# A change to a kernel

A Trainium2 kernel in Tile for eight cores. Each change is traced through the code before it is run; then its result is given, and at the end why.

## The inputs

From the reference program:

~~~python
kernel_name = 'mk_xattn_ffn_d1_seqx_r2_95a615'
~~~

The reference program's inputs, by name, type and shape, before any split over the cores:

~~~text
x: bfloat16 [1, 4096, 512]
ctx_1024: bfloat16 [1, 3202, 512]
L0_xattn_Wq: bfloat16 [512, 512]
L0_xattn_bq: bfloat16 [512]
L0_xattn_Wk: bfloat16 [512, 512]
L0_xattn_bk: bfloat16 [512]
L0_xattn_Wv: bfloat16 [512, 512]
L0_xattn_bv: bfloat16 [512]
L0_xattn_Wo: bfloat16 [512, 512]
L0_xattn_bo: bfloat16 [512]
L0_ffn_W_enc: bfloat16 [512, 1024]
L0_ffn_b_enc: bfloat16 [1024]
L0_ffn_W_s2c: bfloat16 [1024, 64]
L0_ffn_b_s2c: bfloat16 [64]
L0_ffn_Wr: bfloat16 [64, 8]
L0_ffn_br: bfloat16 [8]
L0_ffn_W1: bfloat16 [8, 64, 512]
L0_ffn_b1: bfloat16 [8, 512]
L0_ffn_W2: bfloat16 [8, 512, 64]
L0_ffn_b2: bfloat16 [8, 64]
L0_ffn_W_c2s: bfloat16 [64, 1024]
L0_ffn_b_c2s: bfloat16 [1024]
L0_ffn_W_dec: bfloat16 [1024, 512]
L0_ffn_b_dec: bfloat16 [512]
L0_ffn_ln_g: bfloat16 [512]
L0_ffn_ln_b: bfloat16 [512]
~~~

## The kernel

This version passes the check below. Lines that stand in the diff are not repeated here, as marked.

~~~python
from concourse import mybir, bass
from concourse.masks import make_identity
BF = mybir.dt.bfloat16
F32 = mybir.dt.float32
ALU = mybir.AluOpType
ACTF = mybir.ActivationFunctionType
AX = mybir.AxisListType
SCALE = 32.0 ** -0.5
EPS = 1e-5
SH0, SH1, SH2 = 25.0, 38.0, 52.0
def input_shard_spec():
    return {}
def kernel(tc, ins, outs):
    nc = tc.nc
    out = outs[0]
    x, ctx = ins["x"], ins["ctx_1024"]
    W = {k.split("_", 2)[2]: ins[k] for k in ins if k.startswith("L0_")}
    with (
        tc.sbuf_pool(name="cst", bufs=1) as cst,
        tc.sbuf_pool(name="wk", bufs=2) as wk,
        tc.sbuf_pool(name="wf", bufs=1) as wf,
        tc.sbuf_pool(name="big", bufs=3) as big,
        tc.sbuf_pool(name="pp", bufs=4) as pp,
        tc.psum_pool(name="pS", bufs=3) as pS,
        tc.psum_pool(name="pX", bufs=1) as pX,
        tc.psum_pool(name="pO", bufs=1) as pO,
    ):
# ... lines 28 to 115 stand in the diff
    V.memset(ones25[:], 0.0)
    V.memset(ones25[0:2, :], 1.0)
# ... lines 118 to 148 stand in the diff
    KT25 = mk("KT25", [128, 128])
    KT24 = mk("KT24", [128, 8, 16])
    V25 = mk("V25", [128, 64])
    V.memset(KT25[:], 0.0)
    V.memset(V25[:], 0.0)
    OR = [mk(f"OR{t}", [128, 4, 128]) for t in range(4)]
    LR = [mk(f"LR{t}", [128, 2, 128], F32) for t in range(4)]
    GT = [mk(f"GT{t}", [128, 8, 512]) for t in range(4)]
    shared = [t_[:] for t_ in (*QT, *KT, *VT, V25r, *OR, *LR, *GT)]
    def ln_stats(src, nm):
        st = wk.tile([128, 6], F32, name="st", tag="st")
        V.bn_stats(st[:], src)
        mv = wk.tile([128, 2], F32, name="mv", tag="mv" + nm)
        V.bn_aggr(mv[:], st[:])
        ve = wk.tile([128, 1], F32, name="ve", tag="ve")
        V.tensor_scalar(ve[:], mv[:, 1:2], EPS, None, ALU.add)
# ... lines 165 to 176 stand in the diff
            sem_i[0] += 1
            tot = 0
            for o, i, pat, kind in items:
# ... lines 180 to 232 stand in the diff
                return KT25[p, :]
            if j == 24:
                return KT24[p].rearrange("p R k -> p (R k)")
            return KT[j // 8][p, j % 8, :]
        def vlhs(j, h):
            f = slice(32 * h, 32 * h + 32)
            if j == 25:
                return V25[:, f]
# ... lines 241 to 250 stand in the diff
                n = 256 - c0
                for par in range(2):
                    for h in range(2):
                        v = 2 * par + h
                        T.matmul(S[par][:, h, o0:o0 + n], lhsT=klhs(j, v), rhs=Qf[32 * v:32 * v + 32, q0 + c0:q0 + 256],
                                 start=True, stop=True, skip_group_check=True)
            for par in range(2):
                if b == 0 and chunks[0][0] == 0:
                    A.activation(P[:, par, :, 0:64], S[par][:, :, 0:64], ACTF.Exp, bias=-SH0, scale=SCALE)
# ... lines 260 to 270 stand in the diff
                n = 256 - c0
                st = first and ci == 0
                sp = last and ci == len(chunks) - 1
                on = ones25 if j == 25 else ones
                for q in range(4):
# ... lines 276 to 413 stand in the diff
            ot = wf.tile([128, 512], BF, name="ot", tag="ot")
# ... lines 415 to 452 stand in the diff
~~~

## The check

Each version is built for the chip and then run in the instruction-level simulator with its race detector on. The run must end, and the outputs must be finite and agree with the reference within bounds. A version can fail by a data race, a semaphore race, a deadlock, NaN or inf, wrong values, a read of memory that it has not written, or a refusal by the build. The simulator fills memory that was never written with NaN and refuses most reads of bytes that still belong to an earlier tile. Tile gives a tile its slot at its first write; tiles of one tag take their slots in the order in which the code first writes them, while other ready work may be reordered; a deadlock over slots is found when the kernel is built.

## Change 1, to the kernel above

~~~diff
--- before.py
+++ after.py
@@ -28,88 +28,57 @@
         build(tc, nc, out, x, ctx, W, cst, wk, wf, big, pp, pS, pX, pO)
 def build(tc, nc, out, x, ctx, W, cst, wk, wf, big, pp, pS, pX, pO):
     V, A, G, T = nc.vector, nc.scalar, nc.gpsimd, nc.tensor
-    pid = nc.sync.partition_id()
+    MT = mybir.EngineType
     def mk(name, shape, dt=BF):
         return cst.tile(shape, dt, name=name)
     ident = mk("ident", [128, 128])
-    make_identity(nc, ident[:])
+    wn = {}
+    WT = {n: mk(f"{n}T", [128, 4, 512]) for n in ("Wk", "Wq", "Wv", "Wo")}
+    def load_w(n, eng):
+        wn[n] = big.tile([128, 4, 512], BF, name=f"{n}n", tag="big")
+        eng.dma_start(out=wn[n][:], in_=W[n].rearrange("(m p) i -> p m i", p=128))
+    load_w("Wk", nc.scalar)
+    load_w("Wq", nc.scalar)
+    pid = nc.sync.partition_id()
     xt = [mk(f"xt{t}", [128, 512]) for t in range(4)]
     ct = [mk(f"ct{t}", [128, 512]) for t in range(4)]
-    wn = {}
     def load_x(t):
-        src = x[0, bass.ds(1024 * t + 128 * pid, 128), :].rearrange("(i two) f -> two i f", two=2)
-        for par in range(2):
-            nc.sync.dma_start(out=xt[t][64 * par:64 * par + 64, :], in_=src[par])
+        for b2 in range(2):
+            nc.sync.dma_start(out=xt[t][64 * b2:64 * b2 + 64, :], in_=x[0, bass.ds(1024 * t + 512 * b2 + 64 * pid, 64), :])
     def load_c(t):
         if t < 3:
             nc.sync.dma_start(out=ct[t][:], in_=ctx[0, bass.ds(1024 * t + 128 * pid, 128), :])
         else:
             nc.sync.dma_start(out=ct[3][0:16, :], in_=ctx[0, bass.ds(3072 + 16 * pid, 16), :])
             nc.sync.dma_start(out=ct[3][16:18, :], in_=ctx[0, 3200:3202, :])
-    def load_w(n, eng):
-        wn[n] = big.tile([128, 4, 512], BF, name=f"{n}n", tag="big")
-        if n in ("Wq", "Wk"):
-            src = W[n].rearrange("(S m c) i -> S c m i", m=4, c=16)
-            for s in range(8):
-                eng.dma_start(out=wn[n][16 * s:16 * s + 16, :, :], in_=src[s])
-        else:
-            eng.dma_start(out=wn[n][:], in_=W[n].rearrange("(m p) i -> p m i", p=128))
+    def row1(ap):
+        return ap.rearrange("(o n) -> o n", o=1)
+    def bcast(t_, ap, n):
+        nc.sync.dma_start(out=t_[:], in_=row1(ap[:]).broadcast_to([128, n]))
+    load_c(0)
     load_x(0)
-    load_c(0)
-    load_w("Wk", nc.scalar)
-    load_w("Wq", nc.sync)
-    load_w("Wv", nc.scalar)
-    bqT = mk("bqT", [128, 4])
-    bkT = mk("bkT", [128, 4])
-    for n, t_ in (("bq", bqT), ("bk", bkT)):
-        src = W[n].rearrange("(S m c) -> S c m", m=4, c=16)
-        for s in range(8):
-            nc.sync.dma_start(out=t_[16 * s:16 * s + 16, :], in_=src[s], allow_slow_non_contiguous=True)
-    def bcast(name, ap, n):
-        t_ = mk(name, [128, n])
-        nc.sync.dma_start(out=t_[:], in_=ap[:].rearrange("(o n) -> o n", o=1).broadcast_to([128, n]))
-        return t_
-    bvb = bcast("bvb", W["bv"], 512)
+    e0 = mk("e0", [128, 512])
+    V.memset(e0[:], 0.0)
+    wrm = pO.tile([128, 512], F32, name="wrm", tag="o")
+    for i in range(8):
+        T.matmul(wrm[:], lhsT=e0[:, 0:128], rhs=e0[:], start=True, stop=True)
+    V.memset(e0[0:1, 0:128], 1.0)
+    one1 = mk("one1", [128, 1])
+    V.memset(one1[:], 1.0)
+    A.activation(one1[:], one1[:], ACTF.Exp, bias=-1.0)
+    brow = {}
+    for n in ("bk", "bq"):
+        brow[n] = mk(n + "r", [128, 512])
+        G.memset(brow[n][:], 0.0)
+    ident_build(nc, ident)
+    for n in ("bk", "bq"):
+        nc.sync.dma_start(out=brow[n][0:1, :], in_=row1(W[n][:]))
+    load_w("Wv", nc.sync)
+    bvb = mk("bvb", [128, 512])
+    bcast(bvb, W["bv"], 512)
+    load_c(1)
     load_x(1)
-    load_c(1)
-    bob = bcast("bob", W["bo"], 512)
-    load_w("Wo", nc.sync)
-    wenc = mk("wenc", [128, 4, 1024])
-    nc.sync.dma_start(out=wenc[:], in_=W["W_enc"].rearrange("(k p) n -> p k n", p=128))
-    ws2c = mk("ws2c", [128, 8, 64])
-    nc.sync.dma_start(out=ws2c[:], in_=W["W_s2c"].rearrange("(k p) n -> p k n", p=128))
-    w1a = mk("w1a", [65, 8, 512])
-    nc.sync.dma_start(out=w1a[0:64], in_=W["W1"].rearrange("e m n -> m e n"))
-    nc.sync.dma_start(out=w1a[64:65], in_=W["b1"].rearrange("(o e) n -> o e n", o=1))
-    w2 = mk("w2", [128, 8, 4, 64])
-    for e in range(8):
-        nc.sync.dma_start(out=w2[:, e], in_=W["W2"][e].rearrange("(k p) n -> p k n", p=128))
-    wc2s = mk("wc2s", [65, 1024])
-    nc.sync.dma_start(out=wc2s[0:64], in_=W["W_c2s"][:, :])
-    nc.sync.dma_start(out=wc2s[64:65], in_=W["b_c2s"][:].rearrange("(o n) -> o n", o=1))
-    wdec = mk("wdec", [128, 8, 512])
-    nc.sync.dma_start(out=wdec[:], in_=W["W_dec"].rearrange("(k p) n -> p k n", p=128))
-    wra = mk("wra", [65, 8])
-    nc.sync.dma_start(out=wra[0:64], in_=W["Wr"][:, :])
-    nc.sync.dma_start(out=wra[64:65], in_=W["br"][:].rearrange("(o n) -> o n", o=1))
-    bs2c = mk("bs2c", [64, 1])
-    nc.sync.dma_start(out=bs2c[:], in_=W["b_s2c"][:].rearrange("(n o) -> n o", o=1), allow_slow_non_contiguous=True)
-    bs2cf = mk("bs2cf", [64, 1], F32)
-    V.tensor_copy(bs2cf[:], bs2c[:])
-    gb = bcast("gb", W["ln_g"], 512)
-    lbb = bcast("lbb", W["ln_b"], 512)
-    rows = {}
-    for n, ap, ln in (("benc", W["b_enc"][:], 1024), ("b2r", W["b2"].rearrange("e m -> (e m)"), 512), ("bdec", W["b_dec"][:], 512)):
-        t_ = mk(n, [128, ln])
-        G.memset(t_[:], 0.0)
-        nc.sync.dma_start(out=t_[0:1, :], in_=ap.rearrange("(o n) -> o n", o=1))
-        rows[n] = t_
-    for t in (2, 3):
-        load_x(t)
-        load_c(t)
-    e0 = mk("e0", [128, 128])
-    V.memset(e0[:], 0.0)
-    V.memset(e0[0:1, :], 1.0)
+    wo_n = None
     ones = mk("ones", [128, 32])
     V.memset(ones[:], 1.0)
     ones25 = mk("ones25", [128, 32])
@@ -118,31 +87,82 @@
     nhalf = mk("nhalf", [128, 1], F32)
     V.memset(nhalf[:], -0.5)
     stat = mk("stat", [128, 4], F32)
-    WT = {n: mk(f"{n}T", [128, 4, 512]) for n in ("Wq", "Wk", "Wv", "Wo")}
+    msk = mk("msk", [128, 2, 64])
+    G.memset(msk[:], 1.0)
+    G.affine_select(msk[:].rearrange("p a (R i) -> p a R i", R=2), msk[:].rearrange("p a (R i) -> p a R i", R=2),
+                    pattern=[[32, 2], [64, 2], [1, 32]], compare_op=ALU.is_ge, fill=0.0, base=0, channel_multiplier=-1)
+    wenc = mk("wenc", [128, 4, 1024])
+    ws2c = mk("ws2c", [128, 8, 64])
+    w1a = mk("w1a", [65, 8, 512])
+    w2 = mk("w2", [128, 32, 64])
+    wc2s = mk("wc2s", [65, 1024])
+    wdec = mk("wdec", [128, 8, 512])
+    wra = mk("wra", [65, 8])
+    bs2c = mk("bs2c", [64, 1])
+    bs2cf = mk("bs2cf", [64, 1], F32)
+    bob, gb, lbb = mk("bob", [128, 512]), mk("gb", [128, 512]), mk("lbb", [128, 512])
+    rows = {n: mk(n, [128, ln]) for n, ln in (("benc", 1024), ("b2r", 512), ("bdec", 512))}
+    gate_t = mk("gate_t", [128, 8])
+    def late_loads():
+        for t_ in rows.values():
+            G.memset(t_[:], 0.0)
+        sy = nc.sync
+        load_w("Wo", sy)
+        sy.dma_start(out=wenc[:], in_=W["W_enc"].rearrange("(k p) n -> p k n", p=128))
+        load_c(2)
+        load_x(2)
+        sy.dma_start(out=rows["benc"][0:1, :], in_=row1(W["b_enc"][:]))
+        sy.dma_start(out=ws2c[:], in_=W["W_s2c"].rearrange("(k p) n -> p k n", p=128))
+        sy.dma_start(out=bs2c[:], in_=W["b_s2c"][:].rearrange("(n o) -> n o", o=1), allow_slow_non_contiguous=True)
+        bcast(bob, W["bo"], 512)
+        sy.dma_start(out=wra[0:64], in_=W["Wr"][:, :])
+        sy.dma_start(out=wra[64:65], in_=row1(W["br"][:]))
+        sy.dma_start(out=w1a[0:64], in_=W["W1"].rearrange("e m n -> m e n"))
+        sy.dma_start(out=w1a[64:65], in_=W["b1"].rearrange("(o e) n -> o e n", o=1))
+        sy.dma_start(out=w2[:], in_=W["W2"].rearrange("e (k p) n -> p (e k) n", p=128))
+        sy.dma_start(out=rows["b2r"][0:1, :], in_=row1(W["b2"].rearrange("e m -> (e m)")))
+        sy.dma_start(out=wc2s[0:64], in_=W["W_c2s"][:, :])
+        sy.dma_start(out=wc2s[64:65], in_=row1(W["b_c2s"][:]))
+        sy.dma_start(out=wdec[:], in_=W["W_dec"].rearrange("(k p) n -> p k n", p=128))
+        sy.dma_start(out=rows["bdec"][0:1, :], in_=row1(W["b_dec"][:]))
+        bcast(gb, W["ln_g"], 512)
+        bcast(lbb, W["ln_b"], 512)
+        load_x(3)
+        load_c(3)
     evc = [0]
-    def evac_copy(o, i):
-        evc[0] += 1
-        if evc[0] % 2:
-            V.tensor_copy(o, i)
-        else:
-            A.activation(o, i, ACTF.Copy)
-    def wtrans(n):
+    def wtrans(n, eng=None):
         if n == "Wo":
             wop = big.tile([128, 4, 512], BF, name="wop", tag="big")
             for m in range(4):
                 G.tensor_copy(wop[:, m, :].rearrange("p (a R c) -> p R a c", a=4, R=8),
                               wn[n][:, m, :].rearrange("p (R a c) -> p R a c", R=8, a=4))
+            yield
         for k in range(4):
-            ps = pS.tile([128, 512], BF, name="ps_wt", tag="S")
+            if n == "Wo":
+                ps = pO.tile([128, 512], BF, name="ps_wt", tag="o")
+            else:
+                ps = pS.tile([128, 512], BF, name="ps_wt", tag="S")
             for m in range(4):
-                if n == "Wo":
-                    src = wop[:, m, 128 * k:128 * k + 128]
-                else:
-                    src = wn[n][:, m, 128 * k:128 * k + 128]
-                T.transpose(ps[:, 128 * m:128 * m + 128], src, ident[:])
-            evac_copy(WT[n][:, k, :], ps[:])
-            yield
-    QT = [mk(f"QT{t}", [128, 8, 64]) for t in range(4)]
+                src = wop if n == "Wo" else wn[n]
+                T.transpose(ps[:, 128 * m:128 * m + 128], src[:, m, 128 * k:128 * k + 128], ident[:])
+            o, i = WT[n][:, k, :], ps[:]
+            if n in ("Wq", "Wk"):
+                o = o.rearrange("p (m S c) -> p S m c", m=4, S=8)
+                i = i.rearrange("p (S m c) -> p S m c", m=4, S=8)
+            if n != "Wo" and k % 2:
+                A.activation(o, i, ACTF.Copy)
+            else:
+                V.tensor_copy(o, i)
+            yield
+    bT = {n: mk(n + "T", [128, 4], F32) for n in ("bk", "bq")}
+    def bias_t(n):
+        bp = mk(n + "p", [128, 512])
+        V.tensor_copy(bp[:].rearrange("p (m S c) -> p S m c", m=4, S=8), brow[n][:].rearrange("p (S m c) -> p S m c", m=4, S=8))
+        ps = pO.tile([128, 4], F32, name="ps_b", tag="o")
+        for m in range(4):
+            T.matmul(ps[:, m:m + 1], lhsT=bp[:, 128 * m:128 * m + 128], rhs=e0[:, 0:1], start=(m == 0), stop=(m == 3), skip_group_check=True)
+        V.tensor_copy(bT[n][:], ps[:])
+    QT = [mk(f"QT{t}", [128, 2, 8, 32]) for t in range(4)]
     KT = [mk(f"KT{t}", [128, 8, 128 if t < 3 else 18]) for t in range(4)]
     VT = [mk(f"VT{t}", [128, 8, 64]) for t in range(3)] + [mk("VT3", [128, 64])]
     V25r = mk("V25r", [2, 8, 64])
@@ -165,12 +185,12 @@
         rs = wk.tile([128, 1], F32, name="rs", tag="rs" + nm)
         G.tensor_tensor(rs[:], ve[:], nhalf[:], ALU.pow)
         return mv, rs
-    def transp(src, n, dst):
-        ps = pO.tile([128, 4, 128], BF, name="ps_t", tag="o")
+    def transp(src, n, dst, pool, tag):
+        ps = pool.tile([128, 4, 128], BF, name="ps_t", tag=tag)
         for k in range(4):
             T.transpose(ps[:, k, 0:n], src[0:n, 128 * k:128 * k + 128], ident[0:n, 0:n])
         V.tensor_copy(dst[:, :, 0:n], ps[:, :, 0:n])
-    with tc.collective(replica_groups=[list(range(8))], shared_outs=shared, sems=14) as cc:
+    with tc.collective(replica_groups=[list(range(8))], shared_outs=shared, sems=16) as cc:
         sem_i = [0]
         def exchange(items):
             sem = cc.sems[sem_i[0]]
@@ -180,53 +200,76 @@
                 sz = {"sizes": {"a": 4, "c": 16}} if "(a c) (S f)" in pat else {}
                 tot += cc.remote_dma_broadcast_einops(o, i, remote_sem=sem, **{kind: pat}, **sz)
             cc.wait_inc(sem, tot, acquire=[it[0] for it in items])
-        def qkv(t):
-            nk = 128 if t < 3 else 18
-            cT = wk.tile([128, 4, 128], BF, name="cT", tag="cT")
-            transp(ct[t], nk, cT)
-            yield
-            ks = wk.tile([128, 4, 128], BF, name="ks", tag="ks")
-            ps = pO.tile([128, 4, 128], F32, name="ps_k", tag="o")
-            for m in range(4):
+        PQ = "R (S c) a f -> S (a c) R f"
+        class Qkv:
+            def __init__(self, t):
+                self.t, self.nk = t, (128 if t < 3 else 18)
+                self.early = t == 0
+            def ps(self, shape, dt, nm):
+                if self.early:
+                    return pS.tile(shape, dt, name=nm, tag="S")
+                return pO.tile(shape, dt, name=nm, tag="o")
+            def c_t(self):
+                self.cT = wk.tile([128, 4, 128], BF, name="cT", tag="cT")
+                transp(ct[self.t], self.nk, self.cT, pO, "o")
+            def k_mm(self):
+                nk = self.nk
+                self.ks = wk.tile([128, 4, 128], BF, name="ks", tag="ks")
+                ps = self.ps([128, 4, 128], F32, "ps_k")
+                for m in range(4):
+                    for k in range(4):
+                        T.matmul(ps[:, m, 0:nk], lhsT=WT["Wk"][:, k, 128 * m:128 * m + 128], rhs=self.cT[:, k, 0:nk],
+                                 start=(m == 0 and k == 0), stop=(m == 3 and k == 3), skip_group_check=True)
+                V.tensor_tensor(self.ks[:, :, 0:nk], ps[:, :, 0:nk], bT["bk"][:].unsqueeze(2).broadcast_to([128, 4, nk]), ALU.add)
+            def ln(self):
+                t = self.t
+                mv, rs = ln_stats(xt[t][:], "q")
+                self.xn = wk.tile([128, 512], BF, name="xn", tag="xn")
+                V.tensor_scalar(self.xn[:], xt[t][:], mv[:, 0:1], rs[:], ALU.subtract, ALU.mult)
+            def x_t(self):
+                self.xT = wk.tile([128, 4, 128], BF, name="xT", tag="xT")
+                transp(self.xn, 128, self.xT, pO, "o")
+            def q_mm(self):
+                self.qs = wk.tile([128, 4, 128], BF, name="qs", tag="qs")
+                ps = self.ps([128, 4, 128], F32, "ps_q")
+                for m in range(4):
+                    for k in range(4):
+                        T.matmul(ps[:, m, :], lhsT=WT["Wq"][:, k, 128 * m:128 * m + 128], rhs=self.xT[:, k, :],
+                                 start=(m == 0 and k == 0), stop=(m == 3 and k == 3), skip_group_check=True)
+                V.tensor_tensor(self.qs[:], ps[:], bT["bq"][:].unsqueeze(2).broadcast_to([128, 4, 128]), ALU.add)
+            def v_mm(self):
+                nk = self.nk
+                self.vs = wk.tile([128, 512], BF, name="vs", tag="vs")
+                ps = self.ps([128, 512], F32, "ps_v")
                 for k in range(4):
-                    T.matmul(ps[:, m, 0:nk], lhsT=WT["Wk"][:, k, 128 * m:128 * m + 128], rhs=cT[:, k, 0:nk],
-                             start=(m == 0 and k == 0), stop=(m == 3 and k == 3), skip_group_check=True)
-            V.tensor_tensor(ks[:, :, 0:nk], ps[:, :, 0:nk], bkT[:].unsqueeze(2).broadcast_to([128, 4, nk]), ALU.add)
-            yield
-            mv, rs = ln_stats(xt[t][:], "q")
-            xn = wk.tile([128, 512], BF, name="xn", tag="xn")
-            V.tensor_scalar(xn[:], xt[t][:], mv[:, 0:1], rs[:], ALU.subtract, ALU.mult)
-            xT = wk.tile([128, 4, 128], BF, name="xT", tag="xT")
-            transp(xn, 128, xT)
-            yield
-            qs = wk.tile([128, 4, 128], BF, name="qs", tag="qs")
-            ps = pO.tile([128, 4, 128], F32, name="ps_q", tag="o")
-            for m in range(4):
-                for k in range(4):
-                    T.matmul(ps[:, m, :], lhsT=WT["Wq"][:, k, 128 * m:128 * m + 128], rhs=xT[:, k, :],
-                             start=(m == 0 and k == 0), stop=(m == 3 and k == 3), skip_group_check=True)
-            V.tensor_tensor(qs[:], ps[:], bqT[:].unsqueeze(2).broadcast_to([128, 4, 128]), ALU.add)
-            yield
-            vs = wk.tile([128, 512], BF, name="vs", tag="vs")
-            ps = pO.tile([128, 512], F32, name="ps_v", tag="o")
-            for k in range(4):
-                T.matmul(ps[0:nk, :], lhsT=cT[:, k, 0:nk], rhs=WT["Wv"][:, k, :], start=(k == 0), stop=(k == 3))
-            V.tensor_tensor(vs[0:nk, :], ps[0:nk, :], bvb[0:nk, :], ALU.add)
-            yield
-            PQ = "R (S c) a f -> S (a c) R f"
-            items = [(QT[t][64 * par:64 * par + 64], qs[:, :, 64 * par:64 * par + 64], PQ, "rearrange") for par in range(2)]
-            items += [(KT[t][64 * par:64 * par + 64], ks[:, :, 0:nk], PQ, "rearrange") for par in range(2)]
-            if t < 3:
-                items.append((VT[t][:], vs[:], "R p (S f) -> S p R f", "rearrange"))
-            else:
-                items.append((VT[3][:], vs[0:16, :], "R p (S f) -> S (R p) f", "rearrange"))
-                items.append((V25r[:], vs[16:18, :], "R p (S f) -> S p R f", "rearrange"))
-            exchange(items)
-            if t == 3:
-                V.tensor_copy(KT24[:], KT[3][:, :, 0:16])
-                V.tensor_copy(KT25[:, 0:2], KT[3][:, 0, 16:18])
-                V.tensor_copy(V25[0:2, :], V25r[:, 0, :])
-            yield
+                    T.matmul(ps[0:nk, :], lhsT=self.cT[:, k, 0:nk], rhs=WT["Wv"][:, k, :], start=(k == 0), stop=(k == 3))
+                V.tensor_tensor(self.vs[0:nk, :], ps[0:nk, :], bvb[0:nk, :], ALU.add)
+            def q_items(self):
+                t = self.t
+                return [(QT[t][64 * par:64 * par + 64, b], self.qs[:, :, 64 * b + 32 * par:64 * b + 32 * par + 32], PQ, "rearrange")
+                        for b in range(2) for par in range(2)]
+            def k_items(self):
+                t = self.t
+                return [(KT[t][64 * par:64 * par + 64], self.ks[:, :, 0:self.nk], PQ, "rearrange") for par in range(2)]
+            def v_items(self):
+                t = self.t
+                if t < 3:
+                    return [(VT[t][:], self.vs[:], "R p (S f) -> S p R f", "rearrange")]
+                return [(VT[3][:], self.vs[0:16, :], "R p (S f) -> S (R p) f", "rearrange"),
+                        (V25r[:], self.vs[16:18, :], "R p (S f) -> S p R f", "rearrange")]
+            def steps(self):
+                self.c_t()
+                self.ln()
+                yield
+                self.k_mm()
+                yield
+                self.x_t()
+                yield
+                self.q_mm()
+                yield
+                self.v_mm()
+                exchange(self.k_items() + self.q_items() + self.v_items())
+                yield
         def klhs(j, v):
             p = slice(32 * v, 32 * v + 32)
             if j == 25:
@@ -241,10 +284,14 @@
             if j == 24:
                 return VT[3][:, f]
             return VT[j // 8][:, j % 8, f]
+        def prep24():
+            V.tensor_copy(KT24[:], KT[3][:, :, 0:16])
+            V.tensor_copy(KT25[:, 0:2], KT[3][:, 0, 16:18])
+            V.tensor_copy(V25[0:2, :], V25r[:, 0, :])
         def qk_exp(b, chunks):
             t, q0 = b // 2, 256 * (b % 2)
             P = pp.tile([128, 2, 2, 512], BF, name="P", tag="P")
-            Qf = QT[t][:].rearrange("p R i -> p (R i)")
+            Qf = QT[t][:].rearrange("p b R i -> p (b R i)")
             S = [pS.tile([128, 2, 512], F32, name=f"S{par}", tag="S") for par in range(2)]
             ncol = chunks[-1][2] + 256 - chunks[-1][1]
             for j, c0, o0, _m in chunks:
@@ -260,11 +307,9 @@
                     A.activation(P[:, par, :, 64:ncol], S[par][:, :, 64:ncol], ACTF.Exp, bias=-SH1, scale=SCALE)
                 else:
                     A.activation(P[:, par, :, 0:ncol], S[par][:, :, 0:ncol], ACTF.Exp, bias=-(SH1 if b == 0 else SH2), scale=SCALE)
-            for j, c0, o0, msk in chunks:
-                if msk:
-                    for par in range(2):
-                        G.affine_select(P[:, par, :, o0:o0 + 64], P[:, par, :, o0:o0 + 64], pattern=[[0, 2], [2, 64]],
-                                        compare_op=ALU.is_ge, fill=0.0, base=par, channel_multiplier=-1)
+            for j, c0, o0, m_ in chunks:
+                if m_:
+                    V.tensor_tensor(P[:, :, :, o0:o0 + 64], P[:, :, :, o0:o0 + 64], msk[:].unsqueeze(2).broadcast_to([128, 2, 2, 64]), ALU.mult)
             return P
         def av(XY, P, chunks, first, last):
             for ci, (j, c0, o0, _m) in enumerate(chunks):
@@ -276,138 +321,151 @@
                     h = q % 2
                     T.matmul(XY[32 * q:32 * q + 32, :, c0:256], lhsT=(vlhs(j, h) if q < 2 else on[:]),
                              rhs=P[:, :, h, o0:o0 + n], start=st, stop=sp, skip_group_check=True)
-        def attention(t):
-            os_ = wk.tile([64, 8, 2, 64], BF, name="os", tag="os")
-            ls_ = wk.tile([128, 8, 2, 64], F32, name="ls", tag="ls")
-            for b in (2 * t, 2 * t + 1):
-                XY = pX.tile([128, 2, 256], F32, name="XY", tag="XY")
-                groups = []
-                nf = min(4 * b, 24)
-                for j in range(0, nf, 2):
-                    groups.append([(j, 0, 0, False), (j + 1, 0, 256, False)])
-                if b < 6:
-                    groups.append([(4 * b, 0, 0, True), (4 * b + 1, 64, 256, True), (4 * b + 3, 192, 448, True)])
-                    groups.append([(4 * b + 2, 128, 0, True)])
-                elif b == 6:
-                    groups.append([(24, 0, 0, True), (25, 64, 256, True)])
-                else:
-                    groups.append([(24, 0, 0, False), (25, 0, 256, False)])
-                prev = None
-                for gi, ch in enumerate(groups):
-                    P = qk_exp(b, ch)
-                    if prev is not None:
-                        av(XY, prev[0], prev[1], prev[2] == 0, False)
-                    prev = (P, ch, gi)
-                    yield
-                av(XY, prev[0], prev[1], prev[2] == 0, True)
-                s0 = 4 * (b % 2)
-                V.tensor_copy(os_[:, s0:s0 + 4], XY[0:64].rearrange("p a (s i) -> p s a i", s=4))
-                V.tensor_copy(ls_[64:128, s0:s0 + 4], XY[64:128].rearrange("p a (s i) -> p s a i", s=4))
-                yield
-            items = [(OR[t][:], os_[:].rearrange("p s a i -> p (s a i)"), "R (a c) (S f) -> S (R c) a f", "rearrange")]
-            for h in range(2):
-                items.append((LR[t][:, h, :], ls_[64 + 32 * h:64 + 32 * h + 16].rearrange("p s a i -> p (s a i)"),
-                              "R c (S f) -> S (R c) f", "rearrange"))
-            exchange(items)
-            yield
-        def ffn(t):
+        def groups_of(b):
+            groups = []
+            nf = min(4 * b, 24)
+            for j in range(0, nf, 2):
+                groups.append([(j, 0, 0, False), (j + 1, 0, 256, False)])
+            if b < 6:
+                groups.append([(4 * b, 0, 0, True), (4 * b + 1, 64, 256, True), (4 * b + 3, 192, 448, True)])
+                groups.append([(4 * b + 2, 128, 0, True)])
+            elif b == 6:
+                groups.append([(24, 0, 0, True), (25, 64, 256, True)])
+            else:
+                groups.append([(24, 0, 0, False), (25, 0, 256, False)])
+            return groups
+        bufs = {}
+        def evac(b, XY):
+            t, b2 = b // 2, b % 2
+            if b2 == 0:
+                bufs[t] = (wk.tile([64, 8, 2, 2, 32], BF, name="os", tag="os"), wk.tile([128, 8, 2, 2, 32], F32, name="ls", tag="ls"))
+            os_, ls_ = bufs[t]
+            V.tensor_copy(os_[:, :, b2], XY[0:64].rearrange("p a (s i) -> p s a i", s=8))
+            V.tensor_copy(ls_[64:128, :, b2], XY[64:128].rearrange("p a (s i) -> p s a i", s=8))
+            if b2 == 1:
+                items = [(OR[t][:], os_[:].rearrange("p s b a i -> p (s b a i)"), "R (a c) (S f) -> S (R c) a f", "rearrange")]
+                for h in range(2):
+                    items.append((LR[t][:, h, :], ls_[64 + 32 * h:64 + 32 * h + 16].rearrange("p s b a i -> p (s b a i)"),
+                                  "R c (S f) -> S (R c) f", "rearrange"))
+                exchange(items)
+        def ffn(t, tail=False):
+            pcnt = [0]
+            def ps1(shape, dt, nm):
+                if tail:
+                    return pS.tile(shape, dt, name=nm, tag="S")
+                return pO.tile(shape, dt, name=nm, tag="o")
             xb = wf.tile([128, 512], F32, name="xb", tag="xb")
             G.tensor_tensor(xb[:], xt[t][:], bob[:], ALU.add)
             rl = wf.tile([128, 2, 128], F32, name="rl", tag="rl")
-            V.reciprocal(rl[:], LR[t][:])
             on = wf.tile([128, 4, 128], BF, name="on", tag="on")
             for h in range(2):
+                V.reciprocal(rl[:, h], LR[t][:, h])
                 V.tensor_tensor(on[:, 2 * h:2 * h + 2], OR[t][:, 2 * h:2 * h + 2], rl[:, h, :].unsqueeze(1).broadcast_to([128, 2, 128]), ALU.mult)
-            jk = wf.tile([128, 256], F32, name="jk", tag="jk")
-            V.scalar_tensor_tensor(jk[:], LR[t][:].rearrange("p a f -> p (a f)"), 1e-5, rl[:].rearrange("p a f -> p (a f)"),
-                                   ALU.mult, ALU.add, accum_out=stat[:, t:t + 1])
-            yield
-            ps = pO.tile([128, 512], F32, name="ps_o", tag="o")
+                if not tail:
+                    yield
+            ps = ps1([128, 512], F32, "ps_o")
             for k in range(4):
                 T.matmul(ps[:], lhsT=on[:, k, :], rhs=WT["Wo"][:, k, :], start=(k == 0), stop=(k == 3))
             x1 = wf.tile([128, 512], F32, name="x1", tag="x1")
             V.tensor_tensor(x1[:], ps[:], xb[:], ALU.add)
-            yield
             mv, rs = ln_stats(x1[:], "f")
             xn = wf.tile([128, 512], BF, name="xn2", tag="xn2")
             V.tensor_scalar(xn[:], x1[:], mv[:, 0:1], rs[:], ALU.subtract, ALU.mult)
             G.tensor_tensor(x1[:], x1[:], lbb[:], ALU.add)
+            yield
+            jk = wf.tile([128, 256], F32, name="jk", tag="jk")
+            V.scalar_tensor_tensor(jk[:], LR[t][:].rearrange("p a f -> p (a f)"), 1e-5, rl[:].rearrange("p a f -> p (a f)"),
+                                   ALU.mult, ALU.add, accum_out=stat[:, t:t + 1])
+            yield
             xT = wf.tile([128, 4, 128], BF, name="xT2", tag="xT2")
-            transp(xn, 128, xT)
-            yield
-            def sigm(ps, nm):
-                th = wf.tile([128, 8, 128], BF, name="th", tag="th")
+            transp(xn, 128, xT, pS if tail else pO, "S" if tail else "o")
+            yield
+            def sigm(ps, sg, hf):
+                th = wf.tile([128, 4, 128], BF, name="th", tag="th")
                 A.activation(th[:], ps[:], ACTF.Tanh, scale=0.5)
-                sg = wf.tile([128, 8, 128], BF, name="sg", tag="sg" + nm)
-                V.tensor_scalar(sg[:], th[:], 0.5, 0.5, ALU.mult, ALU.add)
-                return sg
-            ps = pS.tile([128, 8, 128], F32, name="ps_e", tag="S")
-            for m in range(8):
-                for k in range(4):
-                    T.matmul(ps[:, m, :], lhsT=wenc[:, k, 128 * m:128 * m + 128], rhs=xT[:, k, :],
-                             start=(m % 4 == 0 and k == 0), stop=False, skip_group_check=True)
-                T.matmul(ps[:, m, :], lhsT=rows["benc"][:, 128 * m:128 * m + 128], rhs=e0[:], start=False, stop=(m % 4 == 3), skip_group_check=True)
-            sg = sigm(ps, "e")
-            yield
-            ps = pO.tile([64, 128], F32, name="ps_s", tag="o")
+                V.tensor_scalar(sg[:, 4 * hf:4 * hf + 4], th[:], 0.5, 0.5, ALU.mult, ALU.add)
+            sg = wf.tile([128, 8, 128], BF, name="sge", tag="sge")
+            for hf in range(2):
+                ps = ps1([128, 4, 128], F32, "ps_e")
+                for m4 in range(4):
+                    m = 4 * hf + m4
+                    for k in range(4):
+                        T.matmul(ps[:, m4, :], lhsT=wenc[:, k, 128 * m:128 * m + 128], rhs=xT[:, k, :],
+                                 start=(m4 == 0 and k == 0), stop=False, skip_group_check=True)
+                    T.matmul(ps[:, m4, :], lhsT=rows["benc"][:, 128 * m:128 * m + 128], rhs=e0[:, 0:128], start=False, stop=(m4 == 3), skip_group_check=True)
+                sigm(ps, sg, hf)
+                yield
+            ps = ps1([64, 128], F32, "ps_s")
             for m in range(8):
                 T.matmul(ps[:], lhsT=ws2c[:, m, :], rhs=sg[:, m, :], start=(m == 0), stop=(m == 7))
             ca = wf.tile([65, 128], BF, name="ca", tag="ca")
             V.memset(ca[64:65, :], 1.0)
             V.tensor_scalar(ca[0:64, :], ps[:], bs2cf[:], None, ALU.add)
             yield
-            pr = pO.tile([128, 8], F32, name="ps_r", tag="o")
+            pr = ps1([128, 8], F32, "ps_r")
             T.matmul(pr[:], lhsT=ca[:], rhs=wra[:], start=True, stop=True)
             lg = wf.tile([128, 8], F32, name="lg", tag="lg")
             V.tensor_copy(lg[:], pr[:])
+            hs = big.tile([128, 8, 512], BF, name="hs", tag="big")
+            def w1(e):
+                ph = ps1([128, 4, 128], F32, "ps_h")
+                for m in range(4):
+                    T.matmul(ph[:, m, :], lhsT=w1a[:, e, 128 * m:128 * m + 128], rhs=ca[:],
+                             start=(m == 0), stop=(m == 3), skip_group_check=True)
+                if tail and e % 2:
+                    A.activation(hs[:, e, :], ph[:].rearrange("p m f -> p (m f)"), ACTF.Relu)
+                else:
+                    V.tensor_scalar(hs[:, e, :], ph[:].rearrange("p m f -> p (m f)"), 0.0, None, ALU.max)
+            w1(0)
             m8 = wf.tile([128, 8], F32, name="m8", tag="m8")
             V.max(m8[:], lg[:])
             ex = wf.tile([128, 8], F32, name="ex", tag="ex")
             V.tensor_scalar(ex[:], lg[:], m8[:, 0:1], None, ALU.subtract)
             A.activation(ex[:], ex[:], ACTF.Exp)
+            yield
+            w1(1)
             g8 = wf.tile([128, 8], F32, name="g8", tag="g8")
             sm = wf.tile([128, 1], F32, name="sm", tag="sm")
             V.scalar_tensor_tensor(g8[:], lg[:], m8[:, 1:2], ex[:], ALU.is_ge, ALU.mult, accum_out=sm[:])
             V.reciprocal(sm[:], sm[:])
             V.tensor_scalar(g8[:], g8[:], sm[:], None, ALU.mult)
             yield
-            hs = big.tile([128, 8, 512], BF, name="hs", tag="big")
-            for e2 in range(4):
-                ph = pS.tile([128, 2, 512], F32, name="ps_h", tag="S")
-                for q in range(2):
-                    for m in range(4):
-                        T.matmul(ph[:, q, 128 * m:128 * m + 128], lhsT=w1a[:, 2 * e2 + q, 128 * m:128 * m + 128], rhs=ca[:],
-                                 start=(m == 0), stop=(m == 3), skip_group_check=True)
-                V.tensor_scalar(hs[:, 2 * e2:2 * e2 + 2, :], ph[:], 0.0, None, ALU.max)
-                yield
-            py = pO.tile([128, 8, 64], F32, name="ps_y", tag="o")
-            T.matmul(py[:], lhsT=e0[:], rhs=rows["b2r"][:], start=True, stop=False, skip_group_check=True)
+            for e in range(2, 8):
+                w1(e)
+                yield
+            py = ps1([128, 8, 64], F32, "ps_y")
+            T.matmul(py[:], lhsT=e0[:, 0:128], rhs=rows["b2r"][:], start=True, stop=False, skip_group_check=True)
             for e in range(8):
                 for m in range(4):
-                    T.matmul(py[:, e, :], lhsT=hs[:, e, 128 * m:128 * m + 128], rhs=w2[:, e, m, :],
+                    T.matmul(py[:, e, :], lhsT=hs[:, e, 128 * m:128 * m + 128], rhs=w2[:, 4 * e + m, :],
                              start=False, stop=(e == 7 and m == 3), skip_group_check=True)
-                if e == 3:
-                    yield
+                if e in (2, 5):
+                    yield True
             yg = wf.tile([128, 8, 64], BF, name="yg", tag="yg")
             V.tensor_tensor(yg[:], py[:], g8[:].unsqueeze(2).broadcast_to([128, 8, 64]), ALU.mult)
             yield
-            pe_ = pO.tile([64, 128], F32, name="ps_eo", tag="o")
+            pe_ = ps1([64, 128], F32, "ps_eo")
             for e in range(8):
                 T.matmul(pe_[:], lhsT=yg[:, e, :], rhs=ident[:], start=(e == 0), stop=(e == 7))
             ea = wf.tile([65, 128], BF, name="ea", tag="ea")
             V.memset(ea[64:65, :], 1.0)
             V.tensor_copy(ea[0:64, :], pe_[:])
             yield
-            ps = pS.tile([128, 8, 128], F32, name="ps_c", tag="S")
-            for m in range(8):
-                T.matmul(ps[:, m, :], lhsT=wc2s[:, 128 * m:128 * m + 128], rhs=ea[:],
-                         start=(m % 4 == 0), stop=(m % 4 == 3), skip_group_check=True)
-            sg = sigm(ps, "c")
-            yield
-            pd = pO.tile([128, 512], F32, name="ps_d", tag="o")
-            T.matmul(pd[:], lhsT=e0[:], rhs=rows["bdec"][:], start=True, stop=False)
+            sg = wf.tile([128, 8, 128], BF, name="sgc", tag="sgc")
+            for hf in range(2):
+                ps = ps1([128, 4, 128], F32, "ps_c")
+                for m4 in range(4):
+                    m = 4 * hf + m4
+                    T.matmul(ps[:, m4, :], lhsT=wc2s[:, 128 * m:128 * m + 128], rhs=ea[:],
+                             start=(m4 == 0), stop=(m4 == 3), skip_group_check=True)
+                sigm(ps, sg, hf)
+                yield
+            pd = ps1([128, 512], F32, "ps_d")
+            T.matmul(pd[:], lhsT=e0[:, 0:128], rhs=rows["bdec"][:], start=True, stop=False)
             for m in range(8):
                 T.matmul(pd[:], lhsT=sg[:, m, :], rhs=wdec[:, m, :], start=False, stop=(m == 7))
+                if m == 3:
+                    yield True
             mv, rs = ln_stats(pd[:], "d")
             dg = wf.tile([128, 512], F32, name="dg", tag="dg")
             V.scalar_tensor_tensor(dg[:], pd[:], mv[:, 0:1], gb[:], ALU.subtract, ALU.mult)
@@ -415,38 +473,94 @@
             V.scalar_tensor_tensor(ot[:], dg[:], rs[:], x1[:], ALU.mult, ALU.add)
             yield
             exchange([(GT[t][:], ot[:], "R p f -> S p R f", "repeat")])
-            dst = out[0, 1024 * t:1024 * t + 1024, :].rearrange("(r i two) f -> two i r f", r=8, two=2)
-            for par in range(2):
-                nc.sync.dma_start(out=dst[par], in_=GT[t][64 * par:64 * par + 64])
+            for b2 in range(2):
+                r0 = 1024 * t + 512 * b2
+                nc.sync.dma_start(out=out[0, r0:r0 + 512, :].rearrange("(R r) f -> r R f", R=8), in_=GT[t][64 * b2:64 * b2 + 64])
             yield
         def run(g):
             for _ in g:
                 pass
-        def interleave(main, n_main, sides):
-            side = [s for s in sides]
-            acc = 0.0
-            total = sum(n for _, n in side)
-            def nxt():
-                while side:
-                    try:
-                        next(side[0][0])
-                        return
-                    except StopIteration:
-                        side.pop(0)
-            for _ in main:
-                acc += total / n_main
-                while acc >= 1.0:
-                    acc -= 1.0
-                    nxt()
-            while side:
-                nxt()
-        run(wtrans("Wk"))
-        run(wtrans("Wq"))
-        run(wtrans("Wv"))
-        run(qkv(0))
-        NF, NQ = 17, 7
-        interleave(attention(0), 8, [(qkv(1), NQ), (wtrans("Wo"), 4)])
-        interleave(attention(1), 16, [(qkv(2), NQ), (ffn(0), NF)])
-        interleave(attention(2), 24, [(qkv(3), NQ), (ffn(1), NF)])
-        interleave(attention(3), 29, [(ffn(2), NF)])
-        run(ffn(3))
+        with tc.manual_schedule(engines={MT.PE, MT.Activation, MT.DVE, MT.Pool}):
+            q0 = Qkv(0)
+            run(wtrans("Wk"))
+            q0.c_t()
+            bias_t("bk")
+            q0.k_mm()
+            exchange(q0.k_items())
+            q0.ln()
+            run(wtrans("Wq"))
+            q0.x_t()
+            bias_t("bq")
+            q0.q_mm()
+            exchange(q0.q_items())
+            run(wtrans("Wv"))
+            q0.v_mm()
+            exchange(q0.v_items())
+            V.tensor_copy(wenc[0:1, 0, 0:8], q0.vs[0:1, 0:8])
+            late_loads()
+            slots = [(b, gi, ch) for b in range(8) for gi, ch in enumerate(groups_of(b))]
+            first_slot = {}
+            for i, (b, gi, ch) in enumerate(slots):
+                if gi == 0:
+                    first_slot[b] = i
+            NS = len(slots)
+            D = 3
+            jobs = [
+                [Qkv(1).steps(), 5, 0, first_slot[2] - 2, 0.0],
+                [wtrans("Wo"), 5, 4, first_slot[2] + 2, 0.0],
+                [Qkv(2).steps(), 5, first_slot[2], first_slot[4] - 5, 0.0],
+                [ffn(0), 25, first_slot[2] + D, first_slot[4] + 6, 0.0],
+                [Qkv(3).steps(), 5, first_slot[4], first_slot[6] - 8, 0.0],
+                [ffn(1), 25, first_slot[4] + D, first_slot[6] + 3, 0.0],
+                [ffn(2), 25, first_slot[6] + D, NS - 1, 0.0],
+            ]
+            held = [None]
+            def side(i):
+                for job in jobs:
+                    if job[1] > 0 and i >= job[2]:
+                        job[4] += job[1] / max(job[3] - i, 1)
+                while True:
+                    if held[0] is not None:
+                        job = held[0]
+                        if job[4] < 1.0:
+                            return
+                    else:
+                        ready = [jb for jb in jobs if jb[4] >= 1.0 and jb[1] > 0]
+                        if not ready:
+                            return
+                        job = ready[0]
+                    job[4] -= 1.0
+                    r = next(job[0], "end")
+                    job[1] = 0 if r == "end" else max(job[1] - 1, 1)
+                    held[0] = job if r is True else None
+                    yield
+            prev = None
+            XYs = {}
+            for i, (b, gi, ch) in enumerate(slots):
+                if b == 6 and gi == 0:
+                    prep24()
+                if gi == 0:
+                    XYs[b] = None
+                P = qk_exp(b, ch)
+                sd = side(i)
+                next(sd, None)
+                if prev is not None:
+                    pb, pgi, pch, pP, pl = prev
+                    if pgi == 0:
+                        XYs[pb] = pX.tile([128, 2, 256], F32, name="XY", tag="XY")
+                    av(XYs[pb], pP, pch, pgi == 0, pl)
+                    if pl:
+                        evac(pb, XYs[pb])
+                run(sd)
+                if i == 2:
+                    V.tensor_copy(bs2cf[:], bs2c[:])
+                last = i + 1 == NS or slots[i + 1][0] != b
+                prev = (b, gi, ch, P, last)
+            for job in jobs:
+                run(job[0])
+            pb, pgi, pch, pP, pl = prev
+            av(XYs[pb], pP, pch, False, True)
+            evac(pb, XYs[pb])
+            run(ffn(3, True))
+def ident_build(nc, ident):
+    make_identity(nc, ident[:])
~~~

### Trace

1. Hunks in order.
- Setup: `load_w` loads plain row blocks, `load_x` takes 64-row pieces, and `e0` grows to [128, 512]. New are the warm-up `wrm` (tag "o"), `one1`, `brow` and `ident_build`.
- `msk` and `late_loads` appear. `wtrans` now permutes columns for Wq and Wk, `bias_t` is new, and `QT` becomes [128, 2, 8, 32].
- `transp` takes a pool; `sems=16`; class `Qkv` replaces `qkv`.
- `prep24` is new, and a multiply by `msk` replaces `affine_select` on P.
- `evac` and `bufs` are new. `ffn` uses pO, or pS when `tail`.
- `tc.manual_schedule` covers four engines, with a job scheduler.

2. Weight layout. `wn[p, m, i]` is W[128m+p, i], so the transposed `ps` has W's row number as its column. The evacuation writes column 16-blocks (m S c) from (S m c): WT column 128m+16S+c holds W row 64S+16m+c. `k_mm` slice m then gives partition 16S+c, and `PQ` sends (a c) of core S as its 64 channels. `bias_t` permutes `brow` the same way. `e0` is zero except row 0, columns 0..127, so `rhs=e0[:, 0:1]` selects row 0. Only m=0 has start; per the Trainium skill's PSUM page that clears the bank's bits, and m=1..3 overwrite their own columns. The layout matches.

3. Are the query order and mask consistent? `xt[t]` row 64·b2+r is global 1024t+512·b2+64·pid+r. `q_items` puts columns 64b+32par+i into `QT[t][64*par.., b]`, so in block b column 32R+i is query 512b+64R+32par+i. For diagonal key block 4b+r, key 512b+128r+p, c0=64r gives R=2r+R'. The allowed condition is 64R'+32par+i ≥ p, exactly `pattern=[[32, 2], [64, 2], [1, 32]]`, multiplier -1. For b=6, block 24 starts at key 3072 and the two keys of 25 at 3200, where c0=64 fits.
`evac` splits 256 as s=8, i=32 and fills `os_[:, :, b2]` as s, a, i. The flat f is 64b+32a+i, the owner's local row. The output uses 64R+r, and `GT` holds R on its middle dim. These agree.

4. Could the multiply turn an overflow into NaN, where `affine_select` wrote 0? It needs Exp to overflow on a masked entry: a scaled score above about 113 under SH0, 126 under SH1, 140 under SH2. The shifts were chosen to keep unmasked sums in range, and masked scores come from the same projections. Such a score is not expected; the inputs are left out, so a small doubt stays.

5. Scheduler, first trips. Group counts are 2, 4, 6, 8, 10, 12, 13, 13, so `first_slot` is 0, 2, 6, 12, 20, 30, 42, 55 and NS=68.
`Qkv(1)`, deadline 4: credits 1.25, 1.58, 2.08, 1.08 run steps 1; 2; 3 and 4; 5 at i=0..3. Its exchange is traced at i=3 and `QT[1]` is first read at i=6.
Wo, 5 steps: i=4, 5, two at 6, and 7; `ffn(0)` starts at 9.
`Qkv(2)` has deadline 15: at i=14 the credit added equals the remaining steps, so it ends there, before block 4 at i=20. `Qkv(3)` likewise ends at 33, before `prep24` at 42.

6. Does `held` delay one of these? Only `yield True` sets it, first at an ffn's step 17. `ffn(1)` begins at 23 near 1.14 steps per slot and is near step 12 at i=33. It does not block `Qkv(3)` there. While held, no other job runs, so `py` or `pd` alone has the single "o" slot; main work uses only pS and pX.

7. Do the single-buffer wf tags deadlock when ffn jobs overlap? The ffn yields count 2+1+1+1+2+1+1+1+6+2+1+1+2+1+1+1=25, matching the constant. `ffn(1)` takes steps 1 and 2 at i=23 and 24, writing xb, rl and on, whose earlier readers are `ffn(0)`'s steps 1 to 4. Its `x1` comes in step 3 at i=25. At i=25 `ffn(0)` has credit for all its remaining steps and stands earlier in `jobs`, so its `ot` reads the old `x1` first. `ffn(2)` starts at 45, after `ffn(1)`'s last step at 44. Every slot's last reader precedes the next first write in code order.

8. Tag "big", three slots: Wk, Wq, Wv, then Wo (after `run(wtrans("Wk"))`), wop after Wq, and hs0 after Wv. hs1 follows Wo's last copy, hs2 follows wop's transposes, and hs3 follows hs0. Each release is earlier in the code. XY, with one slot, is evacuated before the next `pX.tile`. The order is acyclic.

9. Exchanges: q0 has 3, later Qkv 3, `evac` 4, outputs 4, in all 14 of 16 semaphores; each has its own. `evac(1)` runs at i=6, `evac(3)` at 20 and `evac(5)` at 42, ahead of starts 9, 23 and 45. Each send precedes its wait, in the same order on all cores.

10. New reads. The `wenc` corner is written from `vs`, and the DMA then overwrites it; both write one tile. `rows` get memset before row 0 lands. `bs2cf` is copied at i=2, after its load is traced and before any ffn. `w2` merges e (stride 32768) and k (4 × 8192), a legal merge, and is read at 4e+m. `gate_t` is never accessed. Pool operands are all in SBUF.

11. SBUF bytes per partition, small tiles rounded to 32.
- cst: 68,512 through the weights, rows and biases (ident 256, WT 16,384, xt/ct 8,192, e0 1,024, brow 2,048, the rest as shaped); bp 2,048, QT 4,096, KT 6,432, VT 3,200, V25r 1,024, KT25/KT24/V25 640, OR and LR 8,192, GT 32,768. Total 126,912.
- wk 2 × 12,544 = 25,088; big 24,576; pp 16,384; wf 19,104.

The sum is 212,064, against about 208 KiB = 212,992 on the SBUF page. It fits by less than 1,000 bytes, `th` having been halved. Hidden constants of the builder could eat into that margin. PSUM: pS 3×2, pX 1 and pO 1 make 8 banks, with no tile above two.

12. Weighing: no ordering, indexing or slot fault was found. The tight space is the main doubt (a build refusal), then the masked overflow. The riskiest new access is block 2's read of `QT[1]`, closed by `exchange(self.k_items() + self.q_items() + self.v_items())` at i=3. The forecast is a pass.

Verdict before the run: it passes the check (chance of passing: 73 in 100).

### Result

The version passed the check.

## Why change 1 passed

A near version deadlocked:

~~~text
concourse.bass_interp.DeadlockException: Deadlock detected!
Tile ps_k_1450 (needed by I-1451, InstMatmult from kernel.py::221) is waiting for a slot of tag 'o' of pool 'pO' (bufs=1); all of that tag's slots are held by ps_d_1435.
If the tiles on a line above must be live at the same time, raise bufs= for their tag or give some of them another tag.
Core 0, ins I-1452, InstMatmult from kernel.py::221 deadlocked waiting for instruction I-1451, InstMatmult from kernel.py::221 to start in instruction I-1452
Core 0, ins I-1453, InstMatmult from kernel.py::221 deadlocked waiting for instruction I-1452, InstMatmult from kernel.py::221 to start in instruction I-1453
[cut]
~~~

From that version to this one (the hunks that bear on the fault; one other is left out):

~~~diff
--- before.py
+++ after.py
@@ -441,5 +441,5 @@
                              start=False, stop=(e == 7 and m == 3), skip_group_check=True)
                 if e in (2, 5):
-                    yield
+                    yield True
             yg = wf.tile([128, 8, 64], BF, name="yg", tag="yg")
             V.tensor_tensor(yg[:], py[:], g8[:].unsqueeze(2).broadcast_to([128, 8, 64]), ALU.mult)
@@ -466,5 +466,5 @@
                 T.matmul(pd[:], lhsT=sg[:, m, :], rhs=wdec[:, m, :], start=False, stop=(m == 7))
                 if m == 3:
-                    yield
+                    yield True
             mv, rs = ln_stats(pd[:], "d")
             dg = wf.tile([128, 512], F32, name="dg", tag="dg")
@@ -510,23 +510,29 @@
                 [wtrans("Wo"), 5, 4, first_slot[2] + 2, 0.0],
                 [Qkv(2).steps(), 5, first_slot[2], first_slot[4] - 5, 0.0],
-                [ffn(0), 23, first_slot[2] + D, first_slot[4] + 6, 0.0],
+                [ffn(0), 25, first_slot[2] + D, first_slot[4] + 6, 0.0],
                 [Qkv(3).steps(), 5, first_slot[4], first_slot[6] - 8, 0.0],
-                [ffn(1), 23, first_slot[4] + D, first_slot[6] + 3, 0.0],
-                [ffn(2), 23, first_slot[6] + D, NS - 1, 0.0],
+                [ffn(1), 25, first_slot[4] + D, first_slot[6] + 3, 0.0],
+                [ffn(2), 25, first_slot[6] + D, NS - 1, 0.0],
             ]
+            held = [None]
             def side(i):
-                todo = 0.0
                 for job in jobs:
-                    g, n, s0, s1, _c = job
-                    if n <= 0 or i < s0:
-                        continue
-                    left = max(s1 - i, 1)
-                    k = n / left
-                    job[4] += k
-                    while job[4] >= 1.0 and job[1] > 0:
-                        job[4] -= 1.0
-                        job[1] -= 1
-                        next(g, None)
-                        yield
+                    if job[1] > 0 and i >= job[2]:
+                        job[4] += job[1] / max(job[3] - i, 1)
+                while True:
+                    if held[0] is not None:
+                        job = held[0]
+                        if job[4] < 1.0:
+                            return
+                    else:
+                        ready = [jb for jb in jobs if jb[4] >= 1.0 and jb[1] > 0]
+                        if not ready:
+                            return
+                        job = ready[0]
+                    job[4] -= 1.0
+                    r = next(job[0], "end")
+                    job[1] = 0 if r == "end" else max(job[1] - 1, 1)
+                    held[0] = job if r is True else None
+                    yield
             prev = None
             XYs = {}
~~~

The fragile place is the one "o" slot of `pO` under `tc.manual_schedule`, where code order is the PE order. `ffn` pauses inside the accumulations of `py` and `pd`. A job that opens another "o" tile during such a pause puts its matmul ahead of the matmuls that would free the slot.

The near version did that. `ffn` has 25 yields, but its jobs counted 23, and yield 23 is the pause inside `pd`. Recounting its credits, `ffn(0)` spends its last one at i=25, and the count then keeps it out of later slots. `Qkv(3)` stands later in `jobs` and reaches `k_mm` in that same slot. The pair is likely these two: the message names `ps_k_1450` and the holder `ps_d_1435`, but not the t.

Here the count is 25, and `held[0] = job if r is True else None` lets no other job step until the paused one resumes. `ffn(0)` pauses after step 18 at i=20 and resumes at i=21; steps 23 and 24 fall together at i=24, before `k_mm` at i=25. By this recount the count already removes that collision, while `held` forbids it inside the slot loop for any credits (the closing `run(job[0])` pass does not consult it); neither alone was run. The rule comes from the code and the message; Tile finds the cycle while building.

On a chip. No chip run of this version is shown, and a pass in the simulator leaves that open.

The trace in hindsight. The forecast was right. Step 6 decided it, with step 7's recount of 25: while `held` is set no other job steps, so a paused `py` or `pd` keeps the "o" slot safely. One number of step 5 is false: by the printed credits `Qkv(3)` runs its fifth step at i=32, not 33; its conclusion, that this comes before `prep24` at 42, stands. Step 6 tested only `ffn(1)` against `Qkv(3)`; the nearer neighbour is `ffn(0)`, whose pauses fall at i=20 and i=24, inside the span of `Qkv(3)`. Step 12 ranked the read of `QT[1]` above this place.

Step 4 rested on left-out inputs and a guess about the shifts. The run settles that doubt for the tested data only. It also settles the narrow margin of step 11 for the build.

To carry over. When generators that share a one-slot PSUM tag are interleaved under a fixed engine order, find each pause inside an open accumulation, check what may run before it resumes, and recount the yields against the step budget.
